# A change to a kernel

A Trainium2 kernel in raw Bass. Each change is traced through the code before it is run; then its result is given, and at the end why.

## The inputs

The reference program's inputs, by name, type and shape:

~~~text
x: float32 [16, 256, 128]
ctx_1024: float32 [16, 64, 128]
L0_xattn_Wq: float32 [128, 128]
L0_xattn_bq: float32 [128]
L0_xattn_Wk: float32 [128, 128]
L0_xattn_bk: float32 [128]
L0_xattn_Wv: float32 [128, 128]
L0_xattn_bv: float32 [128]
L0_xattn_Wo: float32 [128, 128]
L0_xattn_bo: float32 [128]
L0_ffn_Wr: float32 [128, 8]
L0_ffn_br: float32 [8]
L0_ffn_W1: float32 [8, 128, 512]
L0_ffn_b1: float32 [8, 512]
L0_ffn_W2: float32 [8, 512, 128]
L0_ffn_b2: float32 [8, 128]
~~~

## The kernel

This version passes the check below. Lines that stand in the diff are not repeated here, as marked.

~~~python
import numpy as np
import concourse.bass as bass
from concourse import mybir
from contextlib import ExitStack
F32 = mybir.dt.float32
F32R = mybir.dt.float32r
U32 = mybir.dt.uint32
ALU = mybir.AluOpType
ACT = mybir.ActivationFunctionType
AX_X = mybir.AxisListType.X
P = 128
HEADS = 16
HG = 4
GROUPS = HEADS // HG
PARTS = 3
EPS = 1e-5
_WIDTHS = [("ident", P), ("wq_t", P), ("wk_t", P), ("wv_t", P), ("wo_t", P), ("bv_row", P), ("bo_row", P),
           ("wr", 8), ("br_row", 8), ("bq_col", 1), ("bk_col", 1), ("k_mask", HG), ("v_mask", 64), ("head_sel", HEADS)]
COL = {}
_at = 0
for _name, _w in _WIDTHS:
    COL[_name] = (_at, _at + _w)
    _at += _w
CONST_W = _at
def xattn_moe_kernel(nc, x, ctx_t, consts, experts, out):
    B, TOK, D = x.shape
    KEYS = ctx_t.shape[2] // 2
    QT = TOK // P
    HD = D // HEADS
    FC = 4
    F = FC * P
    NE = experts.shape[0]
    GR = HG * HD
    SR = PARTS * GR
    MR = SR + HEADS
    GK = HG * KEYS
    PAIRS = HEADS // 2
    SCALE = 1.0 / float(np.sqrt(np.float32(HD)))
    assert D == P and QT == 2 and 2 * KEYS == P and SR == 96
    with ExitStack() as ctx:
        def sb(name, shape, dt=F32):
            return ctx.enter_context(nc.sbuf_tensor(name, shape, dt))
        def psum(name, shape):
            return ctx.enter_context(nc.psum_tensor(name, shape, F32))
        def sem(name):
            return ctx.enter_context(nc.semaphore(name))
        cst = sb("cst", [P, CONST_W])
# ... lines 48 to 58 stand in the diff
        ve2 = sb("ve2", [P, 2, QT, 1])
        xn1 = sb("xn1", [P, 2, QT, D])
        xn1_t = sb("xn1_t", [P, TOK])
        q_parts = sb("q_parts", [P, 2, PARTS, TOK], F32R)
        q_stack = sb("q_stack", [P, 2, GROUPS, TOK], F32R)
        k_parts = sb("k_parts", [P, PARTS, B * KEYS], F32R)
# ... lines 65 to 71 stand in the diff
        inv_sum = sb("inv_sum", [P, TOK])
# ... lines 73 to 79 stand in the diff
        route = sb("route", [1, NE])
        route_top = sb("route_top", [1, 8])
        expert_id = sb("expert_id", [1, 2, 8], U32)
        EW = F + FC + F + D
        ew = sb("ew", [P, 2, EW])
        hid_t = sb("hid_t", [P, FC, TOK])
        y_sb = sb("y_sb", [P, 2, QT, D])
        ps_max = [psum(f"ps_max{k}", [P, 512]) for k in range(2)]
        ps_pv = psum("ps_pv", [P, 2, TOK])
        ps_q = psum("ps_q", [P, 2, TOK])
        ps_o = psum("ps_o", [P, 2, TOK])
        ps_ring = [psum(f"ps_ring{k}", [P, 2, TOK]) for k in range(3)]
        def const(name):
            a, b = COL[name]
            return cst[:, a:b]
        def w1_of(par, c):
            return ew[:, par, c * P:(c + 1) * P]
        def b1_of(par, c):
            return ew[:, par, F + c:F + c + 1]
        def w2_of(par, c):
            return ew[:, par, F + FC + c * D:F + FC + (c + 1) * D]
        def b2_of(par):
            return ew[:, par, F + FC + F:EW]
        XLOADS = [0, 1, 4, 10, B]
        x_in = [sem(f"x_in{k}") for k in range(len(XLOADS) - 1)]
        cst_in = sem("cst_in")
        ctx_in = sem("ctx_in")
# ... lines 107 to 113 stand in the diff
        khi_copied = sem("khi_copied")
# ... lines 115 to 125 stand in the diff
        st2_raw = sem("st2_raw")
        st2_done = sem("st2_done")
        xn2_done = sem("xn2_done")
        route_done = sem("route_done")
        top_done = sem("top_done")
# ... lines 131 to 138 stand in the diff
        xn2t_done = sem("xn2t_done")
        k_proj = sem("k_proj")
        v_proj = sem("v_proj")
        tr1_done = sem("tr1_done")
        q_proj = sem("q_proj")
# ... lines 144 to 149 stand in the diff
        logit_done = sem("logit_done")
        up_done = sem("up_done")
# ... lines 152 to 164 stand in the diff
        def pipeline(engine, step, after_step=None):
            def peeled(t):
                step(0, t, lambda k: 0 <= t + k < B, lambda k: t + k)
                if after_step and t in after_step:
                    after_step[t]()
            for t in range(-1, 5):
                peeled(t)
            with engine.Fori(2, B // 2 - 1) as i:
                for j in (1, 2):
                    step(i, j, lambda k: True, lambda k: 4)
            for t in range(B - 1, LAST):
                peeled(t)
        block = ctx.enter_context(nc.Block())
        @block.sync
        def _(sp):
            def load_x(k):
                a, b = XLOADS[k], XLOADS[k + 1]
                sp.dma_start(x_sb[:, a:b], x[a:b].rearrange("b (p q) d -> p b q d", q=QT)).then_inc(x_in[k], 16)
            load_x(0)
            load_x(1)
            load_x(2)
            load_x(3)
            sp.wait_ge(khi_done, 2)
            sp.wait_ge(khi_copied, 4)
            for g in range(GROUPS):
                sp.dma_start(k_stack[:, g, :], k_parts[GR * g:GR * (g + 1)].bitcast(F32)).then_inc(kstack_in, 16)
            def step(i, j, has, age):
# ... lines 192 to 197 stand in the diff
                    for g in range(GROUPS):
                        sp.dma_start(q_stack[0:SR, par, g, :].bitcast(F32),
                                     q_parts[GR * g:GR * (g + 1), par].bitcast(F32)).then_inc(qstack_in[par], 16)
                if has(-1):
                    n, par = 2 * i + j - 1, (j - 1) % 2
                    sp.wait_ge(maxt_done, n + 1)
# ... lines 204 to 221 stand in the diff
            pipeline(sp, step)
            for par in range(2):
                sp.wait_ge(y_out[par], 16 * (B // 2))
        @block.gpsimd
# ... lines 226 to 233 stand in the diff
                pool.wait_ge(ve_done, n + 1)
# ... lines 235 to 242 stand in the diff
                        pool.wait_ge(x1_done, n - 1)
# ... lines 244 to 249 stand in the diff
                        pool.wait_ge(s_done, GROUPS * (n - 1))
                    for g in range(GROUPS):
                        nc.gpsimd.tensor_tensor(
                            k_diag[0:SR, par, g * GK:(g + 1) * GK].rearrange("r (h k) -> r h k", h=HG),
# ... lines 254 to 270 stand in the diff
                pool.wait_ge(kstack_in, 16 * GROUPS)
                for k in range(1, len(x_in)):
                    pool.wait_ge(x_in[k], 16)
            pipeline(pool, step, {-1: rest_loaded})
        @block.scalar
        def _(act):
            act.dma_start(cst[:], consts).then_inc(cst_in, 16)
            act.dma_start(ctx_sb[:], ctx_t.rearrange("b p k -> p b k")).then_inc(ctx_in, 16)
            act.wait_ge(cst_in, 16)
            for c in range(2):
                act.wait_ge(k_proj, c + 1)
                nc.scalar.activation(k_parts[:, 0, c * 512:(c + 1) * 512], ps_max[c][:], ACT.Identity,
                                     bias=const("bk_col")).then_inc(khi_done, 1)
            def exp_group(i, j, g):
                n = 2 * i + j
                act.wait_ge(s_done, GROUPS * n + g + 1)
                nc.scalar.activation(probs_t[:, 2 * g:2 * g + 2, :], ps_ring[(2 + g) % 3][:], ACT.Exp,
                                     scale=SCALE).then_inc(exp_done, 1)
            def step(i, j, has, age):
                if has(0):
                    n, u, par = 2 * i + j, i + j // 2, j % 2
# ... lines 292 to 309 stand in the diff
                        nc.scalar.activation(hid_t[:, c, :], ps_ring[c // 2][:, c % 2, :], ACT.Relu,
                                             bias=b1_of(par, c)).then_inc(hid_done, 1)
                if has(1):
                    n = 2 * i + j + 1
                    act.wait_ge(tr1_done, n + 1)
                    if age(1) >= 1:
                        act.wait_ge(q_proj, n)
                    nc.scalar.copy(xn1_t[:], ps_q[:, 0, :]).then_inc(xn1t_done, 1)
# ... lines 318 to 336 stand in the diff
            ident = const("ident")
            pe.wait_ge(cst_in, 16)
            pe.wait_ge(ctx_in, 16)
            for c in range(2):
                nc.tensor.matmul(ps_max[c][:], const("wk_t"), ctx_sb[:, c * (B // 2):(c + 1) * (B // 2), 0:KEYS],
                                 start=True, stop=True).then_inc(k_proj, 1)
            def project_v():
                for n in range(B):
                    bank = ([ps_o] + ps_ring)[n // 4].rearrange("p a t -> p (a t)")
                    mm = nc.tensor.matmul(bank[:, (n % 4) * D:(n % 4 + 1) * D],
                                          ctx_sb[:, n, :], const("wv_t"), start=True, stop=True)
                    if n % 4 == 3:
                        mm.then_inc(v_proj, 1)
                pe.wait_ge(v_ready, 4)
            def scores_for_max(i, j, q, age):
                n, par = 2 * i + j, j % 2
                for half in range(2):
                    use = 2 * q + half
                    if age >= 1 or use >= 2:
                        pe.wait_ge(max_done, 4 * n + use - 1)
                    for g in (2 * half, 2 * half + 1):
                        mm = nc.tensor.matmul(ps_max[half][:, (g % 2) * GK:(g % 2 + 1) * GK],
                                              q_stack[0:SR, par, g, q * P:(q + 1) * P],
                                              k_diag[0:SR, par, g * GK:(g + 1) * GK], start=True, stop=True)
                    mm.then_inc(smax_done, 1)
            def scores_t(i, j, g, age, ffn_before):
                n, par = 2 * i + j, j % 2
                if g == 0 and age >= 1:
                    pe.wait_ge(exp_done, 4 * n)
                if g in (1, 2):
# ... lines 367 to 373 stand in the diff
                    mm = nc.tensor.matmul(ps_ring[(2 + g) % 3][:, c, :],
                                          k_diag[0:MR, par, (2 * g + c) * P:(2 * g + c + 1) * P],
                                          q_stack[0:MR, par, g, :], start=True, stop=True)
                mm.then_inc(s_done, 1)
# ... lines 378 to 398 stand in the diff
                    pe.wait_ge(qstack_in[par], 16 * GROUPS * (u + 1))
                    pe.wait_ge(kdiag_done, GROUPS * (n + 1))
                    scores_for_max(i, j - 1, 0, age(-1))
                if has(0):
                    n = 2 * i + j
# ... lines 404 to 456 stand in the diff
                    if has(-1):
# ... lines 458 to 494 stand in the diff
            dve.wait_ge(x_in[0], 16)
            dve.wait_ge(cst_in, 16)
            def prepare_k():
                a, b = COL["head_sel"]
                for par in range(2):
                    nc.vector.tensor_copy(
                        k_diag[SR:MR, par, :].rearrange("r (h k) -> r h k", h=HEADS),
                        cst[SR:MR, a:b].unsqueeze(2).to_broadcast([HEADS, HEADS, KEYS])).then_inc(sel_done, 1)
                for c in range(2):
                    cols = slice(c * 512, (c + 1) * 512)
                    dve.wait_ge(khi_done, c + 1)
                    nc.vector.scalar_tensor_tensor(
                        out=k_parts[:, 2, cols], in0=ps_max[c][:], scalar=const("bk_col"),
                        in1=k_parts[:, 0, cols].bitcast(F32), op0=ALU.add, op1=ALU.subtract).then_inc(khi_copied, 1)
                    nc.vector.tensor_copy(k_parts[:, 1, cols], k_parts[:, 0, cols].bitcast(F32)
                                          ).then_inc(khi_copied, 1)
                for k in range(1, len(x_in)):
                    dve.wait_ge(x_in[k], 16)
            def prepare_v():
                for c in range(4):
                    dve.wait_ge(v_proj, c + 1)
                    bank = ([ps_o] + ps_ring)[c]
                    nc.vector.tensor_tensor(v_sb[:, 4 * c:4 * (c + 1), :],
                                            bank.rearrange("p a (b d) -> p (a b) d", d=D),
# ... lines 519 to 533 stand in the diff
                nc.vector.tensor_reduce(negmax[:, par, q, half * 8:(half + 1) * 8],
# ... lines 535 to 554 stand in the diff
                    for q in range(QT):
# ... lines 556 to 589 stand in the diff
                    dve.wait_ge(o_proj, n + 1)
                    dve.wait_ge(xbo_done, n + 1)
                    if age(-2) >= 2:
                        dve.wait_ge(x1b2_done, n - 1)
                        dve.wait_ge(xn2_done, QT * (n - 1))
                    nc.vector.tensor_tensor(x1[:, par], ps_o[:, 0, :].rearrange("p (q d) -> p q d", q=QT),
                                            x_bo[:, par], ALU.add).then_inc(x1_done, 1)
                    dve.wait_ge(x1_done, n + 1)
                    for q in range(QT):
# ... lines 599 to 640 stand in the diff
    import concourse.bacc as _bacc
    from concourse.bass_utils import run_bass_kernel_spmd as _run
    a = {k: np.asarray(v) for k, v in inputs.items()}
    x, ctx = a["x"], a["ctx_1024"]
    B, TOK, D = x.shape
    KEYS = ctx.shape[1]
    W1, W2 = a["L0_ffn_W1"], a["L0_ffn_W2"]
    NE, _, F = W1.shape
    HD = D // HEADS
    f32 = np.float32
    order = np.arange(D).reshape(2, 4, 2, HD).transpose(1, 0, 2, 3).reshape(D)
    parts = {name: np.zeros((P, b - a_), f32) for name, (a_, b) in COL.items()}
    parts["ident"][:] = np.eye(P, dtype=f32)
    parts["wq_t"][:] = a["L0_xattn_Wq"].T
    parts["wk_t"][:] = a["L0_xattn_Wk"].T
    parts["wv_t"][:] = a["L0_xattn_Wv"].T[:, order]
    parts["wo_t"][:] = a["L0_xattn_Wo"].T[order]
    parts["bv_row"][:] = a["L0_xattn_bv"][order][None]
    parts["bo_row"][:] = a["L0_xattn_bo"][None]
    parts["wr"][:] = a["L0_ffn_Wr"]
    parts["br_row"][:] = a["L0_ffn_br"][None]
    parts["bq_col"][:, 0] = a["L0_xattn_bq"]
    parts["bk_col"][:, 0] = a["L0_xattn_bk"]
    rows = np.arange(PARTS * HG * HD)
    parts["k_mask"][rows, rows // (PARTS * HD)] = 1.0
    col = np.arange(64)
    parts["v_mask"][:] = ((col % 32) // 8)[None] == (2 * (col // 32))[None] + (np.arange(P) // KEYS)[:, None]
    parts["head_sel"][rows.size:rows.size + HEADS] = np.eye(HEADS, dtype=f32)
    consts = np.concatenate([parts[name] for name in COL], axis=1)
    experts = np.concatenate([
        W1,
        a["L0_ffn_b1"].reshape(NE, F // P, P).transpose(0, 2, 1),
        W2.reshape(NE, F // P, P, D).transpose(0, 2, 1, 3).reshape(NE, P, F // P * D),
        np.broadcast_to(a["L0_ffn_b2"][:, None, :], (NE, P, D)),
    ], axis=2)
    arrays = {"x": x, "ctx_t": np.concatenate([ctx, ctx], axis=1).transpose(0, 2, 1), "consts": consts, "experts": experts}
    nc = _bacc.Bacc("TRN2", target_bir_lowering=False, num_devices=1)
    in_map, args = {}, []
    for name in _ARGS:
        v = np.ascontiguousarray(arrays[name])
        in_map[f"in_{name}"] = v
        args.append(nc.dram_tensor(f"in_{name}", v.shape, mybir.dt.from_np(v.dtype), kind="ExternalInput").ap())
    args.append(nc.dram_tensor("out_y", x.shape, F32, kind="ExternalOutput").ap())
    xattn_moe_kernel(nc, *args)
    r = _run(nc, [in_map], core_ids=[0])
    return r.results[0]["out_y"]
~~~

## The check

Each version is built for the chip and then run in the instruction-level simulator with its race detector on. The run must end, and the outputs must be finite and agree with the reference within bounds. A version can fail by a data race, a semaphore race, a deadlock, NaN or inf, wrong values, a read of memory that it has not written, or a refusal by the build. The simulator fills memory that was never written with NaN and refuses most reads of bytes that still belong to an earlier tile.

## Change 1, to the kernel above

~~~diff
--- before.py
+++ after.py
@@ -48,11 +48,14 @@
         ctx_sb = sb("ctx_sb", [P, B, 2 * KEYS])
         x_sb = sb("x_sb", [P, B, QT, D])
         minus_half = sb("minus_half", [P, QT])
+        minus_one = sb("minus_one", [P, QT])
         eps_sb = sb("eps_sb", [P, QT])
         stats1 = sb("stats1", [P, 2, QT, 6])
         mv1 = sb("mv1", [P, 2, QT, 2])
         rstd1 = sb("rstd1", [P, 2, QT, 1])
         ve1 = sb("ve1", [P, 2, QT, 1])
+        nm1 = sb("nm1", [P, 2, QT, 1])
+        shift1 = sb("shift1", [P, 2, QT, 1])
         stats2 = sb("stats2", [P, 2, QT, 6])
         mv2 = sb("mv2", [P, 2, QT, 2])
         rstd2 = sb("rstd2", [P, 2, QT, 1])
@@ -65,7 +68,7 @@
         k_stack = sb("k_stack", [SR, GROUPS, B * KEYS])
         k_diag = sb("k_diag", [P, 2, GROUPS * GK], F32R)
         v_sb = sb("v_sb", [P, B, D])
-        v_diag = sb("v_diag", [P, PAIRS, 32])
+        v_diag = sb("v_diag", [P, 2, PAIRS, 32])
         negmax = sb("negmax", [P, 2, QT, HEADS])
         negmax_t = sb("negmax_t", [HEADS, 2, TOK], F32R)
         probs_t = sb("probs_t", [P, PAIRS, TOK])
@@ -73,7 +76,7 @@
         attn_t = sb("attn_t", [P, TOK])
         x_bo = sb("x_bo", [P, 2, QT, D])
         x1 = sb("x1", [P, 2, QT, D])
-        x1_b2 = sb("x1_b2", [P, 2, QT, D])
+        x1_b2 = sb("x1_b2", [P, QT, D])
         xn2 = sb("xn2", [P, 2, QT, D])
         xn2_t = sb("xn2_t", [P, 2, TOK])
         tok_sum = sb("tok_sum", [P, 2])
@@ -107,7 +110,8 @@
         kstack_in = sem("kstack_in")
         qstack_in = [sem(f"qstack_in{k}") for k in range(2)]
         max_in = [sem(f"max_in{k}") for k in range(2)]
-        expert_in = [sem(f"expert_in{k}") for k in range(2)]
+        up_in = [sem(f"up_in{k}") for k in range(2)]
+        down_in = [sem(f"down_in{k}") for k in range(2)]
         y_out = [sem(f"y_out{k}") for k in range(2)]
         passed = [sem("sp_passed"), sem("dve_passed")]
         sel_done = sem("sel_done")
@@ -115,11 +119,8 @@
         v_ready = sem("v_ready")
         st1_raw = sem("st1_raw")
         st1_done = sem("st1_done")
-        xn1_done = sem("xn1_done")
         max_done = sem("max_done")
-        qhi_copied = sem("qhi_copied")
         q_done = sem("q_done")
-        vdiag_done = sem("vdiag_done")
         inv_done = sem("inv_done")
         attn_done = sem("attn_done")
         x1_done = sem("x1_done")
@@ -131,8 +132,10 @@
         id_done = sem("id_done")
         y_done = sem("y_done")
         khi_done = sem("khi_done")
+        xn1_done = sem("xn1_done")
         xn1t_done = sem("xn1t_done")
         qhi_done = sem("qhi_done")
+        qhi_copied = sem("qhi_copied")
         maxt_done = sem("maxt_done")
         hid_done = sem("hid_done")
         exp_done = sem("exp_done")
@@ -144,6 +147,7 @@
         smax_done = sem("smax_done")
         tmax_done = sem("tmax_done")
         s_done = sem("s_done")
+        sum_done = sem("sum_done")
         pv_done = sem("pv_done")
         o_proj = sem("o_proj")
         tr2_done = sem("tr2_done")
@@ -152,13 +156,16 @@
         down_done = sem("down_done")
         half_set = sem("half_set")
         ve1_done = sem("ve1_done")
+        nm1_done = sem("nm1_done")
         rstd1_done = sem("rstd1_done")
+        shift1_done = sem("shift1_done")
+        vdiag_done = sem("vdiag_done")
         xbo_done = sem("xbo_done")
         kdiag_done = sem("kdiag_done")
         x1b2_done = sem("x1b2_done")
         ve2_done = sem("ve2_done")
         rstd2_done = sem("rstd2_done")
-        LAST = B + 3
+        LAST = B + 4
         def hold(engine, i):
             if not isinstance(i, int):
                 engine.sem_inc(passed[engine is nc.vector], 1)
@@ -192,6 +199,7 @@
                 if has(0):
                     n, u, par = 2 * i + j, i + j // 2, j % 2
                     sp.wait_ge(q_done, n + 1)
+                    sp.wait_ge(qhi_copied, n + 1)
                     hold(sp, i)
                     if age(0) >= 2:
                         sp.wait_ge(s_done, GROUPS * (n - 1))
@@ -204,18 +212,19 @@
                     sp.dma_start(q_stack[SR:MR, par].bitcast(F32),
                                  negmax_t[:, par, :].bitcast(F32).unsqueeze(1).to_broadcast([HEADS, GROUPS, TOK])
                                  ).then_inc(max_in[par], 16)
-                if has(-2):
-                    n, par = 2 * i + j - 2, (j - 2) % 2
-                    if age(-2) >= 2:
+                if has(-3):
+                    n, par = 2 * i + j - 3, (j - 3) % 2
+                    if age(-3) >= 2:
                         sp.wait_ge(down_done, n - 1)
                         sp.wait_ge(x1b2_done, n - 1)
                     sp.wait_ge(id_done, n + 1)
                     hold(sp, i)
                     e = sp.value_load(expert_id[0:1, par, 0:1], min_val=0, max_val=NE - 1)
-                    sp.dma_start(ew[:, par, :], experts[bass.ds(e, 1)].rearrange("o p c -> p (o c)")
-                                 ).then_inc(expert_in[par], 16)
-                if has(-3):
-                    n, par = 2 * i + j - 3, (j - 3) % 2
+                    for a, b, landed in ((0, F + FC, up_in), (F + FC, EW, down_in)):
+                        sp.dma_start(ew[:, par, a:b], experts[bass.ds(e, 1), :, a:b].rearrange("o p c -> p (o c)")
+                                     ).then_inc(landed[par], 16)
+                if has(-4):
+                    n, par = 2 * i + j - 4, (j - 4) % 2
                     sp.wait_ge(y_done, n + 1)
                     sp.dma_start(out[bass.ds(n, 1)].rearrange("b (p q) d -> p (b q d)", q=QT),
                                  y_sb[:, par].rearrange("p q d -> p (q d)")).then_inc(y_out[par], 16)
@@ -226,8 +235,8 @@
         def _(pool):
             nc.gpsimd.memset(minus_half[:], -0.5).then_inc(half_set, 1)
             nc.gpsimd.memset(eps_sb[:], EPS).then_inc(half_set, 1)
-            def rsqrt(i, j, mv, ve, rstd, st_done, ve_done, rstd_done):
-                n, par = 2 * i + j, j % 2
+            nc.gpsimd.memset(minus_one[:], -1.0).then_inc(half_set, 1)
+            def rsqrt(n, par, mv, ve, rstd, st_done, ve_done, rstd_done):
                 pool.wait_ge(st_done, n + 1)
                 nc.gpsimd.tensor_tensor(ve[:, par], mv[:, par, :, 1:2], eps_sb[:].unsqueeze(2), ALU.add
                                         ).then_inc(ve_done, 1)
@@ -235,8 +244,6 @@
                 nc.gpsimd.tensor_tensor(rstd[:, par], ve[:, par], minus_half[:].unsqueeze(2), ALU.pow
                                         ).then_inc(rstd_done, 1)
             def step(i, j, has, age):
-                if has(1):
-                    rsqrt(i, j + 1, mv1, ve1, rstd1, st1_done, ve1_done, rstd1_done)
                 if has(-2):
                     n, par = 2 * i + j - 2, (j - 2) % 2
                     if age(-2) >= 2:
@@ -244,6 +251,25 @@
                     nc.gpsimd.tensor_tensor(x_bo[:, par], x_sb[:, bass.ds(n, 1)].rearrange("p o q d -> p (o q) d"),
                                             const("bo_row").unsqueeze(1).to_broadcast([P, QT, D]), ALU.add
                                             ).then_inc(xbo_done, 1)
+                if has(1):
+                    n, par = 2 * i + j + 1, (j + 1) % 2
+                    rsqrt(n, par, mv1, ve1, rstd1, st1_done, ve1_done, rstd1_done)
+                    nc.gpsimd.tensor_tensor(nm1[:, par], mv1[:, par, :, 0:1], minus_one[:].unsqueeze(2), ALU.mult
+                                            ).then_inc(nm1_done, 1)
+                    pool.wait_ge(rstd1_done, n + 1)
+                    pool.wait_ge(nm1_done, n + 1)
+                    nc.gpsimd.tensor_tensor(shift1[:, par], nm1[:, par], rstd1[:, par], ALU.mult
+                                            ).then_inc(shift1_done, 1)
+                if has(-1):
+                    n, par = 2 * i + j - 1, (j - 1) % 2
+                    pool.wait_ge(v_ready, 4)
+                    if age(-1) >= 2:
+                        pool.wait_ge(pv_done, n - 1)
+                    nc.gpsimd.tensor_tensor(
+                        v_diag[:, par].rearrange("p (a t) c -> p a t c", a=2),
+                        v_sb[:, bass.ds(n, 1), :].rearrange("p o (t c) -> p o t c", c=32).to_broadcast([P, 2, 4, 32]),
+                        const("v_mask").rearrange("p (a c) -> p a c", a=2).unsqueeze(2).to_broadcast([P, 2, 4, 32]),
+                        ALU.mult).then_inc(vdiag_done, 1)
                 if has(0):
                     n, par = 2 * i + j, j % 2
                     if age(0) >= 2:
@@ -254,17 +280,17 @@
                             k_stack[:, g, bass.ds(n * KEYS, KEYS)].unsqueeze(1).to_broadcast([SR, HG, KEYS]),
                             const("k_mask")[0:SR].unsqueeze(2).to_broadcast([SR, HG, KEYS]), ALU.mult
                         ).then_inc(kdiag_done, 1)
-                if has(-3):
-                    n, u, par = 2 * i + j - 3, i + (j - 3) // 2, (j - 3) % 2
-                    pool.wait_ge(expert_in[par], 16 * (u + 1))
-                    if age(-3) >= 2:
-                        pool.wait_ge(y_done, n - 1)
-                    nc.gpsimd.tensor_tensor(x1_b2[:, par], x1[:, par],
+                if has(-4):
+                    n, u, par = 2 * i + j - 4, i + (j - 4) // 2, (j - 4) % 2
+                    pool.wait_ge(down_in[par], 16 * (u + 1))
+                    if age(-4) >= 1:
+                        pool.wait_ge(y_done, n)
+                    nc.gpsimd.tensor_tensor(x1_b2[:], x1[:, par],
                                             b2_of(par).unsqueeze(1).to_broadcast([P, QT, D]), ALU.add
                                             ).then_inc(x1b2_done, 1)
                 if has(-2):
-                    rsqrt(i, j - 2, mv2, ve2, rstd2, st2_done, ve2_done, rstd2_done)
-            pool.wait_ge(half_set, 2)
+                    rsqrt(2 * i + j - 2, (j - 2) % 2, mv2, ve2, rstd2, st2_done, ve2_done, rstd2_done)
+            pool.wait_ge(half_set, 3)
             pool.wait_ge(x_in[0], 16)
             def rest_loaded():
                 pool.wait_ge(cst_in, 16)
@@ -292,18 +318,37 @@
                     act.wait_ge(q_proj, n + 1)
                     if age(0) >= 2:
                         act.wait_ge(qstack_in[par], 16 * GROUPS * u)
-                    nc.scalar.activation(q_parts[:, par, 0, :], ps_q[:, 1, :], ACT.Identity,
-                                         bias=const("bq_col")).then_inc(qhi_done, 1)
+                    for part, done in ((0, qhi_done), (2, qhi_copied)):
+                        nc.scalar.activation(q_parts[:, par, part, :], ps_q[:, 1, :], ACT.Identity,
+                                             bias=const("bq_col")).then_inc(done, 1)
+                if has(-3):
+                    n, par = 2 * i + j - 3, (j - 3) % 2
+                    act.wait_ge(tr2_done, n + 1)
+                    if age(-3) >= 2:
+                        act.wait_ge(up_done, 2 * (n - 1))
+                        act.wait_ge(logit_done, n - 1)
+                    nc.scalar.activation(xn2_t[:, par, :], ps_o[:, 1, :], ACT.Identity,
+                                         accum_out=tok_sum[:, par:par + 1]).then_inc(xn2t_done, 1)
+                if has(1):
+                    n, par = 2 * i + j + 1, (j + 1) % 2
+                    act.wait_ge(shift1_done, n + 1)
+                    if age(1) >= 2:
+                        act.wait_ge(tr1_done, n - 1)
+                    for q in range(QT):
+                        nc.scalar.activation(xn1[:, par, q, :],
+                                             x_sb[:, bass.ds(n, 1), q, :].rearrange("p o d -> p (o d)"),
+                                             ACT.Identity, scale=rstd1[:, par, q, :], bias=shift1[:, par, q, :]
+                                             ).then_inc(xn1_done, 1)
                 if has(-1):
                     n, u, par = 2 * i + j - 1, i + (j - 1) // 2, (j - 1) % 2
                     act.wait_ge(tmax_done, n + 1)
                     if age(-1) >= 2:
                         act.wait_ge(max_in[par], 16 * u)
                     nc.scalar.copy(negmax_t[:, par, :], ps_q[0:HEADS, 1, :]).then_inc(maxt_done, 1)
-                if has(-3):
-                    n, u, par = 2 * i + j - 3, i + (j - 3) // 2, (j - 3) % 2
-                    act.wait_ge(expert_in[par], 16 * (u + 1))
-                    if age(-3) >= 1:
+                if has(-4):
+                    n, u, par = 2 * i + j - 4, i + (j - 4) // 2, (j - 4) % 2
+                    act.wait_ge(up_in[par], 16 * (u + 1))
+                    if age(-4) >= 1:
                         act.wait_ge(down_done, n)
                     for c in range(FC):
                         act.wait_ge(up_done, 2 * n + c // 2 + 1)
@@ -318,19 +363,8 @@
                 if has(-1):
                     if age(-1) >= 1:
                         act.wait_ge(pv_done, 2 * i + j - 1)
-                    exp_group(i, j - 1, 0)
-                    exp_group(i, j - 1, 1)
-                if has(-2):
-                    n, par = 2 * i + j - 2, (j - 2) % 2
-                    act.wait_ge(tr2_done, n + 1)
-                    if age(-2) >= 2:
-                        act.wait_ge(up_done, 2 * (n - 1))
-                        act.wait_ge(logit_done, n - 1)
-                    nc.scalar.activation(xn2_t[:, par, :], ps_o[:, 1, :], ACT.Identity,
-                                         accum_out=tok_sum[:, par:par + 1]).then_inc(xn2t_done, 1)
-                if has(-1):
-                    exp_group(i, j - 1, 2)
-                    exp_group(i, j - 1, 3)
+                    for g in range(GROUPS):
+                        exp_group(i, j - 1, g)
             pipeline(act, step)
         @block.tensor
         def _(pe):
@@ -367,7 +401,7 @@
                     if age >= 1:
                         pe.wait_ge(exp_done, 4 * (n - 1) + g + 1)
                     if ffn_before:
-                        pe.wait_ge(hid_done, 4 * (n - 2) + 2 * g)
+                        pe.wait_ge(hid_done, 4 * (n - 3) + 2 * g)
                 if g == 3:
                     pe.wait_ge(exp_done, 4 * n + 1)
                 for c in range(2):
@@ -378,21 +412,30 @@
             def up(i, j, half, ring_used):
                 n, par = 2 * i + j, j % 2
                 if ring_used:
-                    pe.wait_ge(exp_done, 4 * (n + 1) + half + 2)
+                    pe.wait_ge(exp_done, 4 * (n + 2) + half + 2)
                 for c in (2 * half, 2 * half + 1):
                     mm = nc.tensor.matmul(ps_ring[half][:, c % 2, :], w1_of(par, c), xn2_t[:, par, :],
                                           start=True, stop=True)
                 mm.then_inc(up_done, 1)
-            def down(i, j, half):
+            def down(i, j):
                 n, par = 2 * i + j, j % 2
-                for c in (2 * half, 2 * half + 1):
+                for c in range(FC):
                     pe.wait_ge(hid_done, 4 * n + c + 1)
                     for q in range(QT):
                         mm = nc.tensor.matmul(ps_pv[:, 0, q * P:(q + 1) * P], hid_t[:, c, q * P:(q + 1) * P],
                                               w2_of(par, c), start=(c == 0 and q == 0), stop=(c == FC - 1),
                                               skip_group_check=True)
-                if half == 1:
-                    mm.then_inc(down_done, 1)
+                mm.then_inc(down_done, 1)
+            def heads_product(i, j, bank, part, weights, done):
+                n = 2 * i + j
+                for a in range(2):
+                    pe.wait_ge(exp_done, GROUPS * n + 2 * a + 2)
+                    for tile in range(4):
+                        c = 4 * a + tile
+                        mm = nc.tensor.matmul(bank[32 * tile:32 * (tile + 1), part, :], weights(a, c),
+                                              probs_t[:, c, :], start=(a == 0), stop=(a == 1),
+                                              tile_position=(0, 32 * tile))
+                mm.then_inc(done, 1)
             def step(i, j, has, age):
                 if has(-1):
                     n, u, par = 2 * i + j - 1, i + (j - 1) // 2, (j - 1) % 2
@@ -404,53 +447,60 @@
                     pe.wait_ge(xn1t_done, n + 1)
                     nc.tensor.matmul(ps_q[:, 1, :], const("wq_t"), xn1_t[:], start=True, stop=True
                                      ).then_inc(q_proj, 1)
+                if has(-3):
+                    n, par = 2 * i + j - 3, (j - 3) % 2
+                    pe.wait_ge(xn2_done, QT * (n + 1))
+                    for q in range(QT):
+                        mm = nc.tensor.transpose(ps_o[:, 1, q * P:(q + 1) * P], xn2[:, par, q, :], ident)
+                    mm.then_inc(tr2_done, 1)
+                if has(-2):
+                    if has(0):
+                        pe.wait_ge(q_done, 2 * i + j + 1)
+                        pe.wait_ge(qhi_copied, 2 * i + j + 1)
+                    heads_product(i, j - 2, ps_q, 0,
+                                  lambda a, c: cst[:, COL["v_mask"][0] + 32 * a:COL["v_mask"][0] + 32 * (a + 1)],
+                                  sum_done)
                 if has(-1):
                     scores_for_max(i, j - 1, 1, age(-1))
+                if has(-3):
+                    n, par = 2 * i + j - 3, (j - 3) % 2
+                    pe.wait_ge(xn2t_done, n + 1)
+                    nc.tensor.matmul(ps_o[0:1, 0, 0:NE], tok_sum[:, par:par + 1], const("wr"),
+                                     start=True, stop=True).then_inc(logit_done, 1)
+                if has(-4):
+                    n, u, par = 2 * i + j - 4, i + (j - 4) // 2, (j - 4) % 2
+                    pe.wait_ge(up_in[par], 16 * (u + 1))
+                    up(i, j - 4, 0, has(-2))
                 if has(-2):
-                    n = 2 * i + j - 2
-                    if has(-3):
+                    n, par = 2 * i + j - 2, (j - 2) % 2
+                    if has(-5):
+                        pe.wait_ge(y_done, n - 2)
+                    elif has(-3):
                         pe.wait_ge(attn_done, n)
-                    if has(-4):
-                        pe.wait_ge(y_done, n - 1)
                     pe.wait_ge(vdiag_done, n + 1)
-                    for a in range(2):
-                        pe.wait_ge(exp_done, GROUPS * n + 2 * a + 2)
-                        for part in range(2):
-                            for tile in range(4):
-                                c = 4 * a + tile
-                                m0, m1 = COL["v_mask"][0] + 32 * a, COL["v_mask"][0] + 32 * (a + 1)
-                                weights = v_diag[:, c, :] if part == 0 else cst[:, m0:m1]
-                                mm = nc.tensor.matmul(ps_pv[32 * tile:32 * (tile + 1), part, :], weights,
-                                                      probs_t[:, c, :], start=(a == 0 and part == 0),
-                                                      stop=(a == 1), tile_position=(0, 32 * tile),
-                                                      skip_group_check=True)
-                    mm.then_inc(pv_done, 1)
+                    heads_product(i, j - 2, ps_pv, 0, lambda a, c: v_diag[:, par, c, :], pv_done)
                 if has(-1):
                     n, par = 2 * i + j - 1, (j - 1) % 2
                     pe.wait_ge(max_done, 4 * (n + 1))
-                    if has(0):
+                    if has(-2):
+                        pe.wait_ge(inv_done, n)
+                    elif has(0):
                         pe.wait_ge(q_done, n + 2)
-                    elif age(-1) >= 1:
-                        pe.wait_ge(maxt_done, n)
+                        pe.wait_ge(qhi_copied, n + 2)
                     for q in range(QT):
                         mm = nc.tensor.transpose(ps_q[0:HEADS, 1, q * P:(q + 1) * P], negmax[:, par, q, :], ident)
                     mm.then_inc(tmax_done, 1)
-                if has(-3):
-                    n, u, par = 2 * i + j - 3, i + (j - 3) // 2, (j - 3) % 2
-                    pe.wait_ge(expert_in[par], 16 * (u + 1))
-                    pe.wait_ge(xn2t_done, n + 1)
-                    up(i, j - 3, 0, has(-2))
+                if has(-4):
+                    up(i, j - 4, 1, has(-2))
                 if has(-2):
                     n = 2 * i + j - 2
                     pe.wait_ge(attn_done, n + 1)
-                    if age(-2) >= 1:
+                    if has(-3):
                         pe.wait_ge(route_done, n)
                     for q in range(QT):
                         mm = nc.tensor.matmul(ps_o[:, 0, q * P:(q + 1) * P], attn_t[:, q * P:(q + 1) * P],
                                               const("wo_t"), start=True, stop=True)
                     mm.then_inc(o_proj, 1)
-                if has(-3):
-                    up(i, j - 3, 1, has(-2))
                 if has(1):
                     n, par = 2 * i + j + 1, (j + 1) % 2
                     pe.wait_ge(xn1_done, QT * (n + 1))
@@ -458,37 +508,23 @@
                         pe.wait_ge(maxt_done, n - 1)
                     elif has(0):
                         pe.wait_ge(q_done, n)
+                        pe.wait_ge(qhi_copied, n)
                     for q in range(QT):
                         mm = nc.tensor.transpose(ps_q[:, 0, q * P:(q + 1) * P], xn1[:, par, q, :], ident)
                     mm.then_inc(tr1_done, 1)
-                if has(-3):
-                    n = 2 * i + j - 3
+                if has(-4):
+                    n, u, par = 2 * i + j - 4, i + (j - 4) // 2, (j - 4) % 2
+                    pe.wait_ge(down_in[par], 16 * (u + 1))
                     if has(-2):
-                        pe.wait_ge(attn_done, n + 2)
-                    elif age(-3) >= 1:
+                        pe.wait_ge(attn_done, n + 3)
+                    elif age(-4) >= 1:
                         pe.wait_ge(y_done, n)
-                    down(i, j - 3, 0)
+                    down(i, j - 4)
                 if has(-1):
                     n, u, par = 2 * i + j - 1, i + (j - 1) // 2, (j - 1) % 2
                     pe.wait_ge(max_in[par], 16 * (u + 1))
-                    scores_t(i, j - 1, 0, age(-1), has(-3))
-                    scores_t(i, j - 1, 1, age(-1), has(-3))
-                if has(-2):
-                    n, par = 2 * i + j - 2, (j - 2) % 2
-                    pe.wait_ge(xn2_done, QT * (n + 1))
-                    for q in range(QT):
-                        mm = nc.tensor.transpose(ps_o[:, 1, q * P:(q + 1) * P], xn2[:, par, q, :], ident)
-                    mm.then_inc(tr2_done, 1)
-                if has(-1):
-                    scores_t(i, j - 1, 2, age(-1), has(-3))
-                    scores_t(i, j - 1, 3, age(-1), has(-3))
-                if has(-2):
-                    n, par = 2 * i + j - 2, (j - 2) % 2
-                    pe.wait_ge(xn2t_done, n + 1)
-                    nc.tensor.matmul(ps_o[0:1, 0, 0:NE], tok_sum[:, par:par + 1], const("wr"),
-                                     start=True, stop=True).then_inc(logit_done, 1)
-                if has(-3):
-                    down(i, j - 3, 1)
+                    for g in range(GROUPS):
+                        scores_t(i, j - 1, g, age(-1), has(-4))
             pipeline(pe, step, {0: project_v})
         @block.vector
         def _(dve):
@@ -519,15 +555,6 @@
                                             const("bv_row").unsqueeze(1).to_broadcast([P, 4, D]), ALU.add
                                             ).then_inc(v_ready, 1)
                 dve.wait_ge(v_ready, 4)
-            def spread_v(i, j, age):
-                n = 2 * i + j
-                if age >= 1:
-                    dve.wait_ge(pv_done, n)
-                nc.vector.tensor_tensor(
-                    v_diag[:].rearrange("p (a t) c -> p a t c", a=2),
-                    v_sb[:, bass.ds(n, 1), :].rearrange("p o (t c) -> p o t c", c=32).to_broadcast([P, 2, 4, 32]),
-                    const("v_mask").rearrange("p (a c) -> p a c", a=2).unsqueeze(2).to_broadcast([P, 2, 4, 32]),
-                    ALU.mult).then_inc(vdiag_done, 1)
             def reduce_max(i, j, q, half):
                 n, par = 2 * i + j, j % 2
                 dve.wait_ge(smax_done, 4 * n + 2 * q + half + 1)
@@ -535,20 +562,19 @@
                                         ps_max[half][:].rearrange("p (h k) -> p h k", k=KEYS),
                                         AX_X, ALU.max, negate=True).then_inc(max_done, 1)
             def step(i, j, has, age):
-                if has(1):
-                    n, par = 2 * i + j + 1, (j + 1) % 2
-                    for q in range(QT):
-                        st = nc.vector.bn_stats(stats1[:, par, q, :],
-                                                x_sb[:, bass.ds(n, 1), q, :].rearrange("p o d -> p (o d)"))
-                    st.then_inc(st1_raw, 1)
                 if has(-1):
                     if age(-1) >= 2:
                         dve.wait_ge(tmax_done, 2 * i + j - 2)
                     reduce_max(i, j - 1, 0, 0)
                 if has(1):
+                    n, par = 2 * i + j + 1, (j + 1) % 2
+                    for q in range(QT):
+                        st = nc.vector.bn_stats(stats1[:, par, q, :],
+                                                x_sb[:, bass.ds(n, 1), q, :].rearrange("p o d -> p (o d)"))
+                    st.then_inc(st1_raw, 1)
                     dve.wait_ge(st1_raw, n + 1)
                     if age(1) >= 2:
-                        dve.wait_ge(xn1_done, QT * (n - 1))
+                        dve.wait_ge(shift1_done, n - 1)
                 if has(-1):
                     reduce_max(i, j - 1, 0, 1)
                 if has(1):
@@ -556,34 +582,43 @@
                         st = nc.vector.bn_aggr(mv1[:, par, q, :], stats1[:, par, q, :])
                     st.then_inc(st1_done, 1)
                 if has(0):
-                    n0, par0 = 2 * i + j, j % 2
+                    n0, u0, par0 = 2 * i + j, i + j // 2, j % 2
                     dve.wait_ge(qhi_done, n0 + 1)
+                    if age(0) >= 2:
+                        dve.wait_ge(qstack_in[par0], 16 * GROUPS * u0)
                     nc.vector.scalar_tensor_tensor(
                         out=q_parts[:, par0, 1, :], in0=ps_q[:, 1, :], scalar=const("bq_col"),
                         in1=q_parts[:, par0, 0, :].bitcast(F32), op0=ALU.add, op1=ALU.subtract
-                    ).then_inc(qhi_copied, 1)
-                    nc.vector.tensor_copy(q_parts[:, par0, 2, :], q_parts[:, par0, 0, :].bitcast(F32)
-                                          ).then_inc(q_done, 1)
+                    ).then_inc(q_done, 1)
                 if has(-1):
                     reduce_max(i, j - 1, 1, 0)
                     reduce_max(i, j - 1, 1, 1)
-                if has(1):
-                    dve.wait_ge(rstd1_done, n + 1)
-                    if age(1) >= 2:
-                        dve.wait_ge(tr1_done, n - 1)
-                    for q in range(QT):
-                        nc.vector.tensor_scalar(xn1[:, par, q, :],
-                                                x_sb[:, bass.ds(n, 1), q, :].rearrange("p o d -> p (o d)"),
-                                                mv1[:, par, q, 0:1], rstd1[:, par, q, :],
-                                                ALU.subtract, ALU.mult).then_inc(xn1_done, 1)
+                if has(-3):
+                    n, u, par = 2 * i + j - 3, i + (j - 3) // 2, (j - 3) % 2
+                    dve.wait_ge(logit_done, n + 1)
+                    if age(-3) >= 1:
+                        dve.wait_ge(id_done, n)
+                    if age(-3) >= 2:
+                        dve.wait_ge(up_in[par], 16 * u)
+                    nc.vector.scalar_tensor_tensor(out=route[:], in0=ps_o[0:1, 0, 0:NE], scalar=1.0 / TOK,
+                                                   in1=const("br_row")[0:1], op0=ALU.mult, op1=ALU.add
+                                                   ).then_inc(route_done, 1)
+                    dve.wait_ge(route_done, n + 1)
+                    hold(dve, i)
+                    nc.vector.max(route_top[:], route[:]).then_inc(top_done, 1)
+                    dve.wait_ge(top_done, n + 1)
+                    hold(dve, i)
+                    nc.vector.max_index(expert_id[:, par, :], route_top[:], route[:]).then_inc(id_done, 1)
                 if has(-2):
-                    n, par = 2 * i + j - 2, (j - 2) % 2
+                    n = 2 * i + j - 2
+                    dve.wait_ge(sum_done, n + 1)
+                    if age(-2) >= 1:
+                        dve.wait_ge(attn_done, n)
+                    nc.vector.reciprocal(inv_sum[:], ps_q[:, 0, :]).then_inc(inv_done, 1)
+                    dve.wait_ge(inv_done, n + 1)
                     dve.wait_ge(pv_done, n + 1)
                     if age(-2) >= 1:
-                        dve.wait_ge(attn_done, n)
                         dve.wait_ge(o_proj, n)
-                    nc.vector.reciprocal(inv_sum[:], ps_pv[:, 1, :]).then_inc(inv_done, 1)
-                    dve.wait_ge(inv_done, n + 1)
                     nc.vector.tensor_tensor(attn_t[:], ps_pv[:, 0, :], inv_sum[:], ALU.mult).then_inc(attn_done, 1)
                 if has(-2):
                     n, par = 2 * i + j - 2, (j - 2) % 2
@@ -599,42 +634,25 @@
                         st = nc.vector.bn_stats(stats2[:, par, q, :], x1[:, par, q, :])
                     st.then_inc(st2_raw, 1)
                     dve.wait_ge(st2_raw, n + 1)
-                if has(-1):
-                    spread_v(i, j - 1, age(-1))
-                if has(-2):
+                    hold(dve, i)
                     for q in range(QT):
                         st = nc.vector.bn_aggr(mv2[:, par, q, :], stats2[:, par, q, :])
                     st.then_inc(st2_done, 1)
+                if has(-4):
+                    n4, u, par4 = 2 * i + j - 4, i + (j - 4) // 2, (j - 4) % 2
+                    dve.wait_ge(down_done, n4 + 1)
+                    dve.wait_ge(x1b2_done, n4 + 1)
+                    if age(-4) >= 1:
+                        dve.wait_ge(y_out[1 - par4], 16 * (i + (j - 5) // 2 + 1))
+                    nc.vector.tensor_tensor(y_sb[:, par4], ps_pv[:, 0, :].rearrange("p (q d) -> p q d", q=QT),
+                                            x1_b2[:], ALU.add).then_inc(y_done, 1)
+                if has(-2):
                     dve.wait_ge(rstd2_done, n + 1)
                     if age(-2) >= 2:
                         dve.wait_ge(tr2_done, n - 1)
                     for q in range(QT):
                         nc.vector.tensor_scalar(xn2[:, par, q, :], x1[:, par, q, :], mv2[:, par, q, 0:1],
                                                 rstd2[:, par, q, :], ALU.subtract, ALU.mult).then_inc(xn2_done, 1)
-                if has(-2):
-                    n, u, par = 2 * i + j - 2, i + (j - 2) // 2, (j - 2) % 2
-                    dve.wait_ge(logit_done, n + 1)
-                    if age(-2) >= 1:
-                        dve.wait_ge(id_done, n)
-                    if age(-2) >= 2:
-                        dve.wait_ge(expert_in[par], 16 * u)
-                    nc.vector.scalar_tensor_tensor(out=route[:], in0=ps_o[0:1, 0, 0:NE], scalar=1.0 / TOK,
-                                                   in1=const("br_row")[0:1], op0=ALU.mult, op1=ALU.add
-                                                   ).then_inc(route_done, 1)
-                    dve.wait_ge(route_done, n + 1)
-                    hold(dve, i)
-                    nc.vector.max(route_top[:], route[:]).then_inc(top_done, 1)
-                    dve.wait_ge(top_done, n + 1)
-                    hold(dve, i)
-                    nc.vector.max_index(expert_id[:, par, :], route_top[:], route[:]).then_inc(id_done, 1)
-                if has(-3):
-                    n, u, par = 2 * i + j - 3, i + (j - 3) // 2, (j - 3) % 2
-                    dve.wait_ge(down_done, n + 1)
-                    dve.wait_ge(x1b2_done, n + 1)
-                    if age(-3) >= 2:
-                        dve.wait_ge(y_out[par], 16 * u)
-                    nc.vector.tensor_tensor(y_sb[:, par], ps_pv[:, 0, :].rearrange("p (q d) -> p q d", q=QT),
-                                            x1_b2[:, par], ALU.add).then_inc(y_done, 1)
             pipeline(dve, step, {-1: prepare_k, 0: prepare_v})
 _ARGS = ["x", "ctx_t", "consts", "experts"]
 def kernel(**inputs):
~~~

### Trace

1. Hunks in order.
- Buffers: adds `minus_one`, `nm1`, `shift1`; `v_diag` gains two slots; `x1_b2` loses its two.
- Semaphores: `expert_in` splits into `up_in`/`down_in`; `sum_done`, `nm1_done`, `shift1_done` are new; `xn1_done`, `qhi_copied`, `vdiag_done` move engine. `LAST = B + 4`.
- SP: waits `qhi_copied`; expert load moves to -3 as two DMAs; store moves to -4.
- Pool: third memset, `nm1`/`shift1`, `v_diag`, `x1_b2` at -4.
- ACT: writes q parts 0 and 2, `xn1`, `xn2_t` at -3, hidden layer at -4.
- PE: `sum` goes to `ps_q` part 0, `pv` to `ps_pv` part 0; FFN at -4; transpose and logits at -3.
- DVE: q part 1 only; route at -3; y at -4; `xn1` and `spread_v` gone.

2. Pipeline range. `k_parts` has two 512-column chunks and `project_v` fills four banks of four samples, so B = 16. Peeled t = -1..4, loop i = 2..6 with j = 1, 2 gives t = 5..14, then t = 15..19. The loop claims every `has` true: at t = 5, `has(-5)` means sample 0, which exists. It claims age 4, yet `age(-4)` is really 1 at t = 5. The printed tests on `age(-4)` are all `>= 1`, and those on `age(-3)` at most `>= 2` with sample 2. Consistent.

3. Is `ps_q` (one 2 KiB bank) ordered? PE at step t writes q_proj(t), sum(t-2), tmax(t-1), tr1(t+1).
- q_proj(t) waits `xn1t_done, t+1`; tr1(t), a step earlier, waited `maxt_done` for sample t-2.
- sum waits `q_done` and `qhi_copied` t+1.
- tmax waits `inv_done, n` with n = t-1, so inverse t-2 is done.
- tr1(t+1) waits `maxt_done, n - 1` = t, sample t-1.

At t = 16, `has(0)` is false and sum(14) has no wait on the read of tmax(14). However, step 15 ended with scores_t(14) waiting `max_in`, which SP issues after `maxt_done, n + 1`. The same holds for t = 17. PE writes are separated from readers.

4. Can the two q readers meet? ACT runs part 0 (`qhi_done`), then part 2 (`qhi_copied`), both from `ps_q[:, 1, :]`. DVE waits only `qhi_done, n0 + 1`, then reads the same columns. ACT's second read and DVE's read are therefore unordered. The Trainium skill's PSUM page says ScalarE and VectorE reading one bank × quadrant together collide on the chip. No byte is changed by either, and the q_parts slots they write are different (1 and 2), so no value depends on the order. Whether the check's detector counts two reads as a bank conflict is not shown by the code; this stays open as a real risk.

5. `ps_pv`. pv(t-2) at t = 5 waits `y_done, n - 2` = 1, so y(0) has been read. At t = 4 it takes `attn_done, 2`, covering sample 1. down(t-4) waits `attn_done, n + 3` = t-1, sample t-2. At t = 18 it waits `y_done, 14`, samples to 13. Ordered.

6. Accumulation. sum and pv start each 32-partition tile at a = 0 and accumulate at a = 1; no other matmul to that bank falls between. By the PSUM page, groups in different quadrants of one bank are independent. `skip_group_check` is now absent, but each tile has its own start and stop. Previously part 1 relied on part 0's clear; it now clears for itself.

7. `ps_o`. tr2(t-3) waits `xn2_done`, which follows DVE's x1(t-3) read. logit waits `xn2t_done`, so ACT's read is finished. o_proj(t-2) waits `route_done, n`, so the logits were read. DVE's x1 waits `o_proj, n + 1`.

8. Ring banks. up half 0 waits `exp_done` 4(t-2)+2, group 1, which reads ring 0; half 1 waits 4(t-2)+3, group 2, ring 1. scores_t with n = t-1 waits `hid_done` 4(n-3)+2g: 2 values of sample t-4 for g = 1 and 4 for g = 2. At t = 18 no score shares the ring, and down(13) earlier waited for all of hid(13).

9. LayerNorm 1. Did dropping DVE's `xn1_done` wait expose `rstd1`/`shift1`? Pool overwrites sample t-1's slot after `st1_done` of t+1. DVE reaches that bn_aggr only after reduce_max(t-1), whose `smax_done` follows qstack, q, xn1t, tr1 and hence `xn1_done` of t-1. ACT's old reads are finished. `mv1` and `nm1` are covered by `shift1_done, n - 1`. ACT's x_sb read has no `x_in` wait of its own, but `shift1_done` descends from DVE's waits on `x_in`. The `[P,1]` scale and bias are legal for an ACTIVATE, and -mean·rstd is the right bias. `half_set, 3` matches three memsets.

10. `v_diag`. Pool writes slot (t-1)%2 after `v_ready, 4` and `pv_done, n - 1`; PE reads slot (t-2)%2 after `vdiag_done, n + 1`. Slots match, and the operands are SBUF, which Pool may access. `probs_t` is rewritten after pv(t-2), and sum precedes pv on PE, whose matmuls complete in order.

11. Experts. The slices [0, 516) and [516, 1156) hold w1/b1 and w2/b2. ACT and PE's up wait `up_in`; PE's down and Pool wait `down_in`. SP refills after `down_done, n - 1` and `x1b2_done, n - 1`. DVE's rewrite of `expert_id` waits `up_in` 16u: at t = 5, u = 1, whose DMA was issued after the value load. The next DMA on that semaphore needs the new `id_done`, so no other increment can meet this wait.

12. `x1_b2`, `y_sb`. Pool waits `y_done, n` before the single buffer is reused. x1(t-2) waits `x1b2_done` for t-4, the same slot. At t = 5, y(1) waits `y_out[0]` ≥ 16, store 0. Waiting for each previous store covers slot reuse two samples on.

13. Deadlock at step t. PE's sum needs q(t), after both q0 scores. DVE's route needs logit, ahead of pv and tmax on PE. inv needs sum; tmax needs inv; attn needs pv; tr1 needs xn1, which ACT issues before maxt; hid needs up 1, issued before down. x1(t-2) needs Pool's x1b2(t-4), whose down_in was issued at step t-1. xn2 needs rsqrt at the end of Pool's step, after st2. The order unwinds. `hold` is only an increment, and DVE's `n`, `par` survive to xn2 because the y block uses `n4`, `par4`.

14. Weighing. No write was found unordered with another access, and every count matches its sample. The riskiest new access is the simultaneous ACT/DVE read of `ps_q`; its PE writes are closed by `pe.wait_ge(qhi_copied, 2 * i + j + 1)`, but the two reads remain unordered. Should the detector object to that, a bank conflict would come first. The forecast leans to a pass, with that reservation.

Verdict before the run: it passes the check (chance of passing: 66 in 100).

### Result

The version failed with a data race.

~~~text
PsumBankConflict: PSUM bank conflict (core 0): DVE READ(ps_q) and the earlier Activation READ(ps_q) both use PSUM bank 3, partitions 0-31, and nothing orders them: the earlier instruction is Activation instruction #9 and engine DVE is only synchronized with Activation instructions through #8.
Prior Instruction I-685 : ACT Activation out=[dt.float32r@q_parts_set+512:[[1536, 128], [1, 256]]] in=[dt.float32@ps_q_set+256:[[512, 128], [1, 256]], dt.float32@cst_set+912:[[998, 128], [1, 1]], 1, 0] func=ActivationFunctionType.Identity  update:S[qhi_copied]++1
Current Instruction I-1918 : DVE TensorScalarPtr wait:S[qhi_done]>=1 out=[dt.float32r@q_parts_set+256:[[1536, 128], [1, 256]]] in=[dt.float32@ps_q_set+256:[[512, 128], [1, 256]], dt.float32@cst_set+912:[[998, 128], [1, 1]], dt.float32@q_parts_set:[[1536, 128], [1, 256]]] op0=AluOpType.add reverse0=False op1=AluOpType.subtract reverse1=False apply_transpose=False is_tensor_scalar_addr=False is_scalar_tensor_tensor=True is_tensor_tensor_scan=False negate_second_output=False  update:S[q_done]++1
~~~

## Trying a fix

Step 4 found this: Activation #9 (I-685, update `qhi_copied`) and DVE I-1918 both read `ps_q` in bank 3, while DVE's `qhi_done` wait covers only #8. A `qhi_copied` wait before DVE's read orders them; PE's later waits cannot. No second printed pair shows this slip.

~~~diff
--- before.py
+++ after.py
@@ -585,4 +585,5 @@
                     n0, u0, par0 = 2 * i + j, i + j // 2, j % 2
                     dve.wait_ge(qhi_done, n0 + 1)
+                    dve.wait_ge(qhi_copied, n0 + 1)
                     if age(0) >= 2:
                         dve.wait_ge(qstack_in[par0], 16 * GROUPS * u0)
~~~

`qhi_copied` rises once per sample, so `n0 + 1` names this sample's second ACT read. ACT issues that read directly after the first with no wait on DVE between them, so no cycle forms. The other readers of `ps_q` are separated through `inv_done`, `maxt_done` and `xn1t_done`. The remaining risk is a second fault in this large change, in a left-out line or a semaphore order hidden by the early stop. Chance of passing: 82 in 100.

The patched version passed the check.

The run confirms that DVE's added `qhi_copied` wait ends the conflict and that the build and the whole simulated run then pass; the patched version was not run on a chip. It cures the fault and keeps the whole change. It gives up the overlap of DVE's part 1 with ACT's second read. Part 2 could instead be copied from part 0 of `q_parts` in SBUF, as the removed `tensor_copy` did.

## Why change 1 failed

The rule that decides the case is on the Trainium skill's PSUM page: two engines may not access one bank × quadrant at once, reads against reads included. Before the change, ACT read the projected q once, DVE waited for that read, and DVE made part 2 from SBUF.

A run on a chip can go wrong: the page measured such paired reads raising `PSUM_COLLISION`, with mostly wrong data. `qhi_done` releases DVE just as ACT's next read can begin, so overlap is likely; not run.

The trace in hindsight. Step 4 found the exact pair and was right that the reads are unordered. Neither read changes a byte, but it went wrong with "so no value depends on the order": the PSUM page it cited says colliding readers mostly get wrong data, reads against reads included.

It then left open whether the detector counts two reads. The check's text does not say, but the page's rule already showed that the version breaks a rule of the chip. Step 14 ranked a certain missing order as a reservation and forecast a pass.

Step 3's "PE writes are separated from readers" holds, but it says nothing of ACT against DVE. The PE wait that step 14 quotes does not order the two reads, as the step itself grants. The patched version passed, so the check met no second fault.

To carry over. When a change makes ScalarE read a PSUM bank once more, check that each ScalarE read, the added one included, is ordered before or after VectorE's read of that bank × quadrant. A wait that covers only the first ScalarE read does not order the second, and two reads by different engines need an order too.
